# A change to a kernel

A Trainium2 kernel in Tile for eight cores. Each change is traced through the code before it is run; then its result is given, and at the end why.

## The inputs

From the reference program:

~~~python
kernel_name = 'mk_decoder_postln_d1_seqx_r4_1db7b8'
~~~

The reference program's inputs, by name, type and shape, before any split over the cores:

~~~text
x: bfloat16 [8, 512, 256]
ctx_1024: bfloat16 [8, 512, 256]
L0_attn_Wq: bfloat16 [256, 256]
L0_attn_Wkv: bfloat16 [256, 512]
L0_attn_q_g: bfloat16 [16]
L0_attn_q_b: bfloat16 [16]
L0_attn_k_g: bfloat16 [16]
L0_attn_k_b: bfloat16 [16]
L0_attn_Wwin: bfloat16 [256, 32]
L0_attn_bwin: bfloat16 [32]
L0_attn_Wout: bfloat16 [256, 256]
L0_ffn_router_w: bfloat16 [8, 256]
L0_ffn_expert_w1: bfloat16 [8, 1024, 256]
L0_ffn_expert_w2: bfloat16 [8, 256, 1024]
~~~

## The kernel

This version passes the check below.

~~~python
import concourse.bass as bass
import concourse.tile as tile
from concourse import mybir
from concourse.libnrt import PhysicalAddress, get_dma_mask_from_physical, logical_to_physical_core_id
F32 = mybir.dt.float32
BF = mybir.dt.bfloat16
AF = mybir.ActivationFunctionType
OP = mybir.AluOpType
AX = mybir.AxisListType
CORES = ("core_a", "core_b", "hbm")
NW = 17
KB = 48
EPS = 1e-5
def input_shard_spec():
    return {"x": (CORES, None, None), "ctx_1024": (CORES, None, None)}
def kernel(tc, ins, outs):
    nc = tc.nc
    ins = {k: (v[:] if len(v.shape) == 1 else v[:, :] if len(v.shape) == 2 else v[:, :, :]) for k, v in ins.items()}
    x = ins["x"].flatten_outer_dims()
    ctx = ins["ctx_1024"].flatten_outer_dims()
    out = outs[0][:, :, :]
    V, S, G, T, SY = nc.vector, nc.scalar, nc.gpsimd, nc.tensor, nc.sync
    with tc.sbuf_pool(name="cst", bufs=1) as C, \
         tc.sbuf_pool(name="wk", bufs=2) as W, \
         tc.psum_pool(name="ps", bufs=1) as PS, \
         tc.tile_pool(name="dr", bufs=1, space=bass.MemoryType.DRAM) as DR:
        class Banks:
            def __init__(self, banks):
                self.use(banks)
            def use(self, banks):
                self.banks, self.n = banks, 0
            def __call__(self, dt=F32):
                b = self.banks[self.n % len(self.banks)]
                self.n += 1
                return PS.tile([128, 512] if dt == F32 else [128, 1024], dt, tag=f"b{b}", name=f"b{b}")
        ps = Banks(list(range(8)))
        class Pinned:
            def __init__(self, engine):
                self.engine = engine
            def __getattr__(self, name):
                call = getattr(self.engine, name)
                return lambda *a, **k: tc.keep_in_program_order(call(*a, **k))
        V, S, T, SY = Pinned(nc.vector), Pinned(nc.scalar), Pinned(nc.tensor), Pinned(nc.sync)
        xT = C.tile([128, 2, 512], BF, name="xT")
        SY.dma_start(out=xT[:], in_=x[:, :], transpose=True)
        wkv = C.tile([128, 2, 512], BF, name="wkv")
        nc.scalar.dma_start(out=wkv[:], in_=ins["L0_attn_Wkv"].rearrange("(k p) n -> p k n", p=128))
        wwin = C.tile([128, 2, 32], BF, name="wwin")
        nc.scalar.dma_start(out=wwin[:], in_=ins["L0_attn_Wwin"].rearrange("(k p) n -> p k n", p=128))
        bwin = C.tile([1, 32], BF, name="bwin")
        nc.scalar.dma_start(out=bwin[:], in_=ins["L0_attn_bwin"].unsqueeze(0))
        wq = C.tile([128, 2, 256], BF, name="wq")
        SY.dma_start(out=wq[:], in_=ins["L0_attn_Wq"].rearrange("(k p) n -> p k n", p=128))
        gb4 = C.tile([16, 4], BF, name="gb4")
        with nc.allow_non_contiguous_dma(reason="four 16-vectors"):
            for i, nm in enumerate(["k_g", "k_b", "q_g", "q_b"]):
                SY.dma_start(out=gb4[:, i:i + 1], in_=ins["L0_attn_" + nm].unsqueeze(1))
        ident = C.tile([128, 128], BF, name="ident")
        V.memset(ident[:], 1.0)
        G.affine_select(ident[:], ident[:], pattern=[[-1, 128]], compare_op=OP.is_equal, fill=0.0, base=0, channel_multiplier=1)
        every = C.tile([128, 8, 4, 256], BF, name="every")
        flat = every[:].rearrange("p r t n -> p (r t n)")
        vr = flat[:, 0:2176].rearrange("p (b n) -> p b n", b=16)
        z = flat[:, 2176:3328].bitcast(F32).rearrange("p (t w h) -> p t w h", t=4, w=9)
        neg = flat[:, 3328:4096]
        lnc = flat[:, 4096:5120].bitcast(F32)
        rsc = flat[:, 5120:5632]
        ones = C.tile([128, 128], BF, name="ones")
        V.memset(ones[:], 1.0)
        busy = Banks([7])()
        for _ in range(32):
            T.matmul(busy[:, 0:128], ones[:], ones[:], start=True, stop=True)
        V.memset(neg, -1e9)
        bm = C.tile([128, 8, 16], BF, name="bm")
        V.memset(bm[:], 1.0 / 16)
        G.affine_select(bm[:], bm[:], pattern=[[-16, 8], [0, 16]], compare_op=OP.is_ge, fill=0.0, base=0, channel_multiplier=1)
        G.affine_select(bm[:], bm[:], pattern=[[16, 8], [0, 16]], compare_op=OP.is_ge, fill=0.0, base=15, channel_multiplier=-1)
        bmf = bm[:].rearrange("p a b -> p (a b)")
        cm = C.tile([128, 128], BF, name="cm")
        V.tensor_sub(cm[:], ident[:], bmf)
        epsc = C.tile([128, 1], F32, name="epsc")
        V.memset(epsc[:], EPS)
        nhalf = C.tile([128, 1], F32, name="nhalf")
        V.memset(nhalf[:], -0.5)
        rr = C.tile([128, 9], F32, name="rr")
        G.iota(rr[:], pattern=[[1, 9]], base=0, channel_multiplier=0, allow_small_or_imprecise_dtypes=True)
        bmc = C.tile([128, 32], BF, name="bmc")
        V.memset(bmc[:], 0.0)
        V.tensor_copy(bmc[:, 0:8], bm[:, :, 0])
        ex = C.tile([128, 4, 128], BF, name="ex")
        for n in range(4):
            V.tensor_copy(ex[:, n].rearrange("p (a b) -> p a b", a=8), ident[:, 32 * n:32 * n + 8].unsqueeze(2).broadcast_to([128, 8, 16]))
        hm = C.tile([128, 4], F32, name="hm")
        V.tensor_add(hm[:], bm[:, 0:4, 0], bm[:, 4:8, 0])
        V.tensor_scalar(hm[:], hm[:], 16.0, None, OP.mult)
        rep = C.tile([16, 8, 16], BF, name="rep")
        V.tensor_copy(rep[:], ident[0:16, 0:16].unsqueeze(1).broadcast_to([16, 8, 16]))
        zr = C.tile([8, 16, 17], BF, name="zr")
        V.memset(zr[:], 0.0)
        V.memset(zr[:, :, 16], 1.0)
        km = C.tile([128, 2, 4, 528], BF, name="km")
        V.memset(km[:, :, :, 0:8], 0.0)
        V.memset(km[:, :, :, 520:528], 0.0)
        vs = C.tile([128, 4, 2, 8, 17], BF, name="vs")
        V.memset(vs[:, :, :, :, 16], 1.0)
        eb = C.tile([128, 4, 16, 64], BF, name="eb")
        (G.memset(eb[:].rearrange("p a b c -> p (a b c)").bitcast(F32), 0.0))
        tiny = C.tile([128, 1], F32, name="tiny")
        S.activation(tiny[:], ones[:, 0:1], AF.Silu)
        pd = DR.tile([512, KB * 16], BF, name="pd")
        vd = DR.tile([528, 272], BF, name="vd")
        for t in range(4):
            S.dma_start(out=pd[t * 128:(t + 1) * 128, :], in_=neg)
        SY.dma_start(out=vd[0:8, :], in_=zr[:].rearrange("p h d -> p (h d)"))
        SY.dma_start(out=vd[520:528, :], in_=zr[:].rearrange("p h d -> p (h d)"))
        ctxT = C.tile([128, 2, 512], BF, name="ctxT")
        SY.dma_start(out=ctxT[:], in_=ctx[:, :], transpose=True)
        xtok = C.tile([128, 4, 256], BF, name="xtok")
        SY.dma_start(out=xtok[:], in_=x.rearrange("(t p) n -> p t n", p=128))
        ctok = C.tile([128, 4, 256], BF, name="ctok")
        SY.dma_start(out=ctok[:], in_=ctx.rearrange("(t p) n -> p t n", p=128))
        wout = C.tile([128, 2, 256], BF, name="wout")
        SY.dma_start(out=wout[:], in_=ins["L0_attn_Wout"].rearrange("(k p) n -> p k n", p=128))
        rw8 = C.tile([8, 256], BF, name="rw8")
        SY.dma_start(out=rw8[:], in_=ins["L0_ffn_router_w"])
        qn = C.tile([128, 2, 512], BF, name="qn")
        hbuf = C.tile([128, 2, 8, 256], BF, name="hbuf")
        hb2 = hbuf[:].rearrange("p a b c -> p a (b c)")
        cen, tm = [hb2[:, i].rearrange("p (n s) -> p n s", n=4) for i in range(2)]
        sqs = {}
        def project(i, c):
            wt = (wkv, wq)[i]
            p = ps()
            for k in range(2):
                T.matmul(p[:], wt[:, k, c * 128: (c + 1) * 128], xT[:, k, :], start=(k == 0), stop=(k == 1))
            s_ = W.tile([128, 512], BF, tag="silu", name="silu", bufs=4)
            S.activation(s_[:], p[:], AF.Silu)
            return s_
        def center(n, s_):
            pc = ps()
            T.matmul(pc[:], cm[:], s_[:], start=True, stop=True)
            if n < 2:
                V.tensor_copy(cen[:, n], pc[:])
            else:
                S.activation(cen[:, n], pc[:], AF.Copy)
            sq = W.tile([128, 512], BF, tag="sq", name="sq", bufs=4)
            V.tensor_tensor(sq[:], cen[:, n], cen[:, n], OP.mult)
            sqs[n] = sq
        sk = [project(0, c) for c in range(2)]
        pw = ps()
        for t in range(4):
            for k in range(2):
                T.matmul(pw[:, t * 32:(t + 1) * 32], xT[:, k, t * 128:(t + 1) * 128], wwin[:, k, :], start=(k == 0), stop=False)
            T.matmul(pw[:, t * 32:(t + 1) * 32], ones[0:1, :], bwin[:], start=False, stop=True)
        wp = C.tile([128, 4, 32], F32, name="wp")
        S.activation(wp[:], pw[:, 0:128].rearrange("p (t n) -> p t n", t=4), AF.Silu)
        sq_ = [project(1, c) for c in range(2)]
        th = C.tile([128, 4, 32], F32, name="th")
        S.activation(th[:], wp[:], AF.Tanh, scale=0.5)
        center(0, sk[0])
        wid = C.tile([128, 4, 16], F32, name="wid")
        V.tensor_scalar(wid[:], th[:, :, 0:16], 4.0, 4.5, OP.mult, OP.add)
        shp = C.tile([128, 4, 16], F32, name="shp")
        V.tensor_scalar(shp[:], th[:, :, 16:32], 4.75, 5.25, OP.mult, OP.add)
        pen = C.tile([128, 4, NW, 16], BF, name="pen")
        pb = C.tile([128, 4, KB, 16], BF, name="pb")
        def slopes(t):
            zt = z[:, t:t + 2]
            V.tensor_tensor(zt, wid[:, t:t + 2].unsqueeze(2).broadcast_to([128, 2, 9, 16]),
                            rr[:].unsqueeze(1).unsqueeze(3).broadcast_to([128, 2, 9, 16]), OP.subtract)
            V.tensor_tensor(zt, zt, shp[:, t:t + 2].unsqueeze(2).broadcast_to([128, 2, 9, 16]), OP.mult)
        def penalties(t):
            V.tensor_scalar(pen[:, t:t + 2, 8:17], z[:, t:t + 2], -1.0, 5000.0, OP.add, OP.mult)
            V.tensor_copy(pen[:, t:t + 2, 0:8], pen[:, t:t + 2, 16:8:-1])
            for u in (t, t + 1):
                dst = bass.AP(pd.tensor, pd.offset + u * 128 * KB * 16, [[32 * KB * 16, 4], [(KB + 1) * 16, 32], [1, NW * 16]])
                SY.dma_start(out=dst, in_=pen[:, u].rearrange("p w h -> p (w h)"))
        def band(t):
            SY.dma_start(out=pb[:, t:t + 2].rearrange("p t k h -> p t (k h)"), in_=pd[t * 128:(t + 2) * 128, :].rearrange("(t p) n -> p t n", p=128))
        slopes(0)
        center(1, sk[1])
        center(2, sq_[0])
        S.activation(z[:, 0:2], z[:, 0:2], AF.Tanh, scale=0.5)
        center(3, sq_[1])
        penalties(0)
        slopes(2)
        for t in range(0, 4, 2):
            p = ps()
            for j in range(2):
                for k in range(2):
                    T.matmul(p[:, j * 256:(j + 1) * 256], xT[:, k, (t + j) * 128:(t + j + 1) * 128], wkv[:, k, 256:512], start=(k == 0), stop=(k == 1))
            for j in range(2):
                S.activation(vs[:, t + j, :, :, 0:16].rearrange("p i j d -> p j i d"),
                             p[:, j * 256:(j + 1) * 256].rearrange("p (j i d) -> p j i d", j=8, i=2), AF.Silu)
        SY.dma_start(out=vd[8:520, :].rearrange("(t p) n -> p t n", p=128), in_=vs[:].rearrange("p t i j d -> p t (i j d)"))
        band(0)
        for i in range(2):
            vsrc = bass.AP(vd.tensor, vd.offset + 136 * i, [[272, KB], [32 * 272, 16], [1, 136]])
            SY.dma_start(out=vr[64 * i:64 * i + KB], in_=vsrc)
        gbf = C.tile([128, 4], F32, name="gbf")
        pg = ps()
        T.matmul(pg[:, 0:4], rep[:].rearrange("p a b -> p (a b)"), gb4[:], start=True, stop=True)
        V.tensor_scalar(gbf[:, 2:4], pg[:, 2:4], 0.25, None, OP.mult)
        V.tensor_copy(gbf[:, 0:2], pg[:, 0:2])
        bh = C.tile([128, 4], F32, name="bh")
        V.tensor_scalar(bh[:], hm[:], gbf[:, 1:2], None, OP.mult)
        pv = ps()
        for n in range(4):
            T.matmul(pv[32 * n:32 * n + 32, :], bmc[:], sqs[n][:], start=True, stop=True)
        S.activation(lnc, pv[:], AF.Ln, bias=epsc[:])
        def ranged(lo, hi, banks):
            w = hi - lo
            ps = Banks(banks)
            S.activation(rsc[:, lo:hi], lnc[:, lo:hi], AF.Exp, scale=-0.5)
            for c in range(2):
                pr = ps()
                for i in range(2):
                    n = 2 * i + c
                    T.matmul(pr[:, i * w:(i + 1) * w], ex[:, n, :], rsc[:, lo:hi], start=True, stop=True)
                for i in range(2):
                    n = 2 * i + c
                    V.scalar_tensor_tensor(tm[:, n, lo:hi], pr[:, i * w:(i + 1) * w], gbf[:, 2 * i:2 * i + 1], cen[:, n, lo:hi], OP.mult, OP.mult)
                for v in (2, 3, 0, 1):
                    if v == 2 or (v == 1 and lo == 0):
                        S.activation(km[:, c, v, 8 + lo:8 + hi], tm[:, c, lo:hi], AF.Identity, bias=bh[:, v:v + 1], scale=hm[:, v:v + 1])
                    else:
                        (G if v == 3 else V).tensor_scalar(km[:, c, v, 8 + lo:8 + hi], tm[:, c, lo:hi], gbf[:, 1:2], hm[:, v:v + 1], OP.add, OP.mult)
                V.tensor_scalar(qn[:, c, lo:hi], tm[:, 2 + c, lo:hi], gbf[:, 3:4], None, OP.add)
        ranged(0, 144, [5, 6])
        S.activation(z[:, 2:4], z[:, 2:4], AF.Tanh, scale=0.5)
        penalties(2)
        band(2)
        V, S, T, SY = nc.vector, nc.scalar, nc.tensor, nc.sync
        w1T = C.tile([128, 8, 2, 1024], BF, name="w1T")
        w2T = C.tile([128, 8, 8, 256], BF, name="w2T")
        for e in range(8):
            for dst, nm in ((w1T, "w1"), (w2T, "w2")):
                d = SY.dma_start(out=dst[:, e], in_=ins["L0_ffn_expert_" + nm][e], transpose=True)
                tc.keep_in_program_order(d)
        cneg = C.tile([128, 128], BF, name="cneg")
        G.memset(cneg[:], 0.0)
        G.affine_select(cneg[:], cneg[:], pattern=[[-1, 128]], compare_op=OP.is_ge, fill=-1e10, base=0, channel_multiplier=1)
        rw = C.tile([128, 2, 8], F32, name="rw")
        rwm = C.tile([8, 1], F32, name="rwm")
        V.tensor_reduce(rwm[:], rw8[:], AX.X, OP.add)
        V.tensor_scalar(rwm[:], rwm[:], 1.0 / 256, None, OP.mult)
        rwc = C.tile([8, 256], F32, name="rwc")
        V.tensor_scalar(rwc[:], rw8[:], rwm[:], None, OP.subtract)
        identf = C.tile([128, 128], F32, name="identf")
        G.tensor_copy(identf[:], ident[:])
        prw = ps()
        for k in range(2):
            T.transpose(prw[:, k * 8:(k + 1) * 8], rwc[:, k * 128:(k + 1) * 128], identf[0:8, 0:8])
        V.tensor_copy(rw[:], prw[:, 0:16].rearrange("p (k e) -> p k e", k=2))
        mean = C.tile([128, 128], BF, name="mean")
        G.memset(mean[:], 1.0 / 256)
        pm = ps()
        for k in range(2):
            T.matmul(pm[:], mean[:], ctxT[:, k, :], start=(k == 0), stop=(k == 1))
        for k in range(2):
            V.tensor_tensor(ctxT[:, k], ctxT[:, k], pm[:], OP.subtract)
        tri = C.tile([128, 128], BF, name="tri")
        G.memset(tri[:], 1.0)
        G.affine_select(tri[:], tri[:], pattern=[[1, 128]], compare_op=OP.is_ge, fill=0.0, base=0, channel_multiplier=-1)
        io = C.tile([128, 256], BF, name="io")
        G.iota(io[:], pattern=[[1, 256]], base=1, channel_multiplier=0, allow_small_or_imprecise_dtypes=True)
        tw = C.tile([128, 4, 8, 2], BF, name="tw")
        for j in range(2):
            G.iota(tw[:, j::2, :, 0], pattern=[[0, 2], [0, 8]], base=128 * j + 1, channel_multiplier=1, allow_small_or_imprecise_dtypes=True)
        Mk = C.tile([128, 4, 8], BF, name="Mk")
        x2h = C.tile([128, 4, 256], BF, name="x2h")
        x2l = C.tile([128, 4, 256], BF, name="x2l")
        ybuf = C.tile([128, 2, 2, 256], BF, name="ybuf")
        yT = C.tile([128, 2, 2, 256], BF, name="yT")
        G.memset(yT[:].rearrange("p a b c -> p (a b c)").bitcast(F32), 0.0)
        G.memset(ybuf[:].rearrange("p a b c -> p (a b c)").bitcast(F32), 0.0)
        mine = C.tile([128, 4, 256], BF, name="mine")
        def ln_stats(src):
            st = W.tile([128, 6], F32, tag="bst", name="bst", bufs=4)
            mv = W.tile([128, 2], F32, tag="bmv", name="bmv", bufs=4)
            V.bn_stats(st[:], src)
            V.bn_aggr(mv[:], st[:])
            r = W.tile([128, 1], F32, tag="r2", name="r2", bufs=4)
            V.tensor_scalar(r[:], mv[:, 1:2], EPS, None, OP.add)
            G.tensor_tensor(r[:], r[:], nhalf[:], OP.pow)
            return mv, r
        def norm(dst, src, mv, r, eng=V):
            eng.tensor_scalar(dst, src, mv[:, 0:1], r[:], OP.subtract, OP.mult)
        def transpose2(ps, dst, src, dt=BF):
            p = ps(dt=dt)
            for k in range(2):
                T.transpose(p[:, k * 128:(k + 1) * 128], src[:, k * 128:(k + 1) * 128], (ident if dt == BF else identf)[:])
            S.activation(dst, p[:, 0:256].rearrange("p (k n) -> p k n", k=2), AF.Copy)
        under_way = []
        busy = Banks([7])()
        def warm(*srcs):
            for src in srcs:
                T.matmul(busy[:, 0:src.shape[-1]], ident[:], src, start=True, stop=True)
        def attn(t):
            ps = Banks([2 * t, 2 * t + 1] if t < 2 else [4, 5]) if t < 3 else Banks([6, 5])
            E = eb[:, t].rearrange("p (c g j) k -> p g c j k", c=2, g=2)
            pbt = pb[:, t].rearrange("p k (c g j) -> p g c j k", c=2, g=2)
            mx = W.tile([128, 2, 8], BF, tag="mx", name="mx", bufs=4)
            scs = []
            for g in range(2):
                sc = ps()
                scs.append(sc)
                T.matmul(sc[:, 0:384].rearrange("p (c j k) -> p c j k", c=2, j=4), ident[:], pbt[:, g], start=True, stop=True)
                for c in range(2):
                    for b in range(4):
                        o = t * 128 + b * 32
                        T.matmul(sc[b * 32:(b + 1) * 32, c * 192:(c + 1) * 192].rearrange("p (j k) -> p j k", j=4),
                                 qn[64 * g:64 * g + 64, c, o:o + 32], km[64 * g:64 * g + 64, c, :, o:o + KB],
                                 start=False, stop=True, skip_group_check=True)
            for g in range(2):
                s3 = scs[g][:, 0:384].rearrange("p (h k) -> p h k", k=KB)
                V.tensor_reduce(mx[:, g], s3, AX.X, OP.max, negate=True)
                T.matmul(scs[g][:, 0:384], ident[:], mx[:, g].unsqueeze(2).broadcast_to([128, 8, KB]),
                         start=False, stop=True, skip_group_check=True)
                for c in range(2):
                    S.activation(E[:, g, c, :, 0:KB], scs[g][:, c * 192:(c + 1) * 192].rearrange("p (j k) -> p j k", j=4), AF.Exp)
                yield
            E = eb[:, t]
            pt = ps(dt=BF)
            at = W.tile([128, 8, 128], BF, tag="at", name="at", bufs=3)
            for u in range(2):
                for j in range(4 * u, 4 * u + 4):
                    T.transpose(pt[:, j * 128:(j + 1) * 128], E[:, 2 * j:2 * j + 2, :].rearrange("p a k -> p (a k)"), ident[:])
            for u in range(2):
                S.activation(at[:, 4 * u:4 * u + 4], pt[:, u * 512:u * 512 + 512].rearrange("p (j n) -> p j n", j=4), AF.Copy)
            warm(*[E[:, 8 * u:8 * u + 8, :].rearrange("p a k -> p (a k)") for u in range(2)])
            yield
            pos = [ps(), ps()]
            for j in range(8):
                for i in range(2):
                    for b in range(4):
                        T.matmul(pos[i][b * 32:(b + 1) * 32, j * 17:(j + 1) * 17], at[64 * i:64 * i + KB, j, b * 32:(b + 1) * 32],
                                 vr[64 * i:64 * i + KB, 4 * t + b, j * 17:(j + 1) * 17], start=True, stop=True)
            yield
            warm(at[:, 0:4].rearrange("p j n -> p (j n)"))
            ri = W.tile([128, 2, 8], F32, tag="ri", name="ri", bufs=4)
            ob = W.tile([128, 8, 2, 16], BF, tag="ob", name="ob", bufs=4)
            for i in range(2):
                po3 = pos[i][:, 0:136].rearrange("p (h d) -> p h d", d=17)
                V.reciprocal(ri[:, i], po3[:, :, 16])
                V.tensor_tensor(ob[:, :, i], po3[:, :, 0:16], ri[:, i].unsqueeze(2).broadcast_to([128, 8, 16]), OP.mult)
            yield
            oT = W.tile([128, 2, 128], BF, tag="oT", name="oT", bufs=4)
            transpose2(ps, oT[:], ob[:].rearrange("p j i d -> p (j i d)"))
            pz = ps()
            for c in range(2):
                T.matmul(pz[:, 0:256], oT[:, c, :], wout[:, c, :], start=(c == 0), stop=(c == 1))
            yield
            tz = W.tile([128, 256], F32, tag="tz", name="tz", bufs=2)
            S.activation(tz, pz[:, 0:256], AF.Tanh, scale=0.5)
            V.scalar_tensor_tensor(tz, tz, 1.0, pz[:, 0:256], OP.add, OP.mult)
            y1 = W.tile([128, 256], F32, tag="y1", name="y1", bufs=3)
            V.scalar_tensor_tensor(y1[:], tz, 0.5, xtok[:, t, :], OP.mult, OP.add)
            yield
            y1b = W.tile([128, 256], BF, tag="y1b", name="y1b", bufs=4)
            S.activation(y1b[:], y1[:], AF.Copy)
            y1T = W.tile([128, 2, 128], BF, tag="y1T", name="y1T", bufs=4)
            transpose2(ps, y1T[:], y1b[:])
            warm(y1b[:], y1b[:])
            mv, r = ln_stats(y1[:])
            yield
            n = (t + 1) * 128
            pq = ps()
            for k in range(2):
                T.matmul(pq[:, 0:n], y1T[:, k, :], ctxT[:, k, 0:n], start=(k == 0), stop=False)
            T.matmul(pq[:, n - 128:n], ident[:], cneg[:], start=False, stop=True)
            warm(y1T[:].rearrange("p k n -> p (k n)"))
            ss = W.tile([128, 1], F32, tag="ss", name="ss", bufs=4)
            m = W.tile([128, 1], F32, tag="m", name="m", bufs=4)
            V.tensor_reduce(m[:], pq[:, 0:n], AX.X, OP.max, negate=True)
            r16 = W.tile([128, 1], F32, tag="r16", name="r16", bufs=4)
            V.tensor_scalar(r16[:], r[:], 1.0 / 16, None, OP.mult)
            V.tensor_tensor(m[:], m[:], r16[:], OP.mult)
            yield
            P = W.tile([128, 512], BF, tag="P", name="P", bufs=3)
            S.activation(P[:, 0:n], pq[:, 0:n], AF.Exp, bias=m[:], scale=r16[:], accum_out=ss[:])
            x1 = W.tile([128, 256], F32, tag="x1", name="x1", bufs=4)
            nb = W.tile([128, 1], F32, tag="nb", name="nb", bufs=4)
            V.scalar_tensor_tensor(nb[:], mv[:, 0:1], -1.0, r[:], OP.mult, OP.mult)
            S.activation(x1[:], y1[:], AF.Identity, bias=nb[:], scale=r[:])
            yield
            pt = ps(dt=BF)
            for i in range(t + 1):
                T.transpose(pt[:, i * 128:(i + 1) * 128], P[:, i * 128:(i + 1) * 128], ident[:])
            PT = W.tile([128, 512], BF, tag="PT", name="PT", bufs=2)
            S.activation(PT[:, 0:n], pt[:, 0:n], AF.Copy)
            warm(P[:, 0:n])
            def keep_hot(n):
                if t in (1, 2) or t == 3 and not len(passed) < 4 and not under_way:
                    warm(*[PT[:, 0:256]] * n)
            passed.add(t)
            if len(passed) == 4:
                S.activation(W.tile([128, 1], BF, tag="gl", name="gl")[:], PT[:, n - 1:n], AF.Gelu)
            pa = ps()
            for i in range(t + 1):
                T.matmul(pa[:, 0:256], PT[:, i * 128:(i + 1) * 128], ctok[:, i, :], start=(i == 0), stop=(i == t))
            keep_hot(5)
            yield
            y2 = W.tile([128, 256], F32, tag="y2", name="y2", bufs=2)
            V.reciprocal(ss[:], ss[:])
            V.scalar_tensor_tensor(y2[:], pa[:, 0:256], ss[:], x1[:], OP.mult, OP.add)
            yield
            y2T = W.tile([128, 2, 128], F32, tag="y2T", name="y2T", bufs=2)
            transpose2(ps, y2T[:], y2[:], F32)
            mv, r = ln_stats(y2[:])
            yield
            keep_hot(4)
            pr_ = ps()
            for k in range(2):
                T.matmul(pr_[:, 0:8], y2T[:, k, :], rw[:, k, :], start=(k == 0), stop=(k == 1))
            keep_hot(4)
            rs_ = W.tile([128, 8], F32, tag="rs_", name="rs_", bufs=4)
            V.tensor_copy(rs_[:], pr_[:, 0:8])
            m8 = W.tile([128, 8], F32, tag="m8", name="m8", bufs=4)
            V.max(m8[:], rs_[:])
            V.tensor_scalar(Mk[:, t], rs_[:], m8[:, 1:2], None, OP.is_ge)
            routed.add(t)
            dd = W.tile([128, 1], F32, tag="dd", name="dd", bufs=4)
            V.tensor_sub(dd[:], m8[:, 1:2], m8[:, 0:1])
            V.tensor_tensor(dd[:], dd[:], r[:], OP.mult)
            x2 = W.tile([128, 256], F32, tag="x2", name="x2", bufs=3)
            nb = W.tile([128, 1], F32, tag="nb2", name="nb2", bufs=2)
            V.scalar_tensor_tensor(nb[:], mv[:, 0:1], -1.0, r[:], OP.mult, OP.mult)
            S.activation(x2h[:, t], y2[:], AF.Identity, bias=nb[:], scale=r[:])
            if t < 2:
                norm(x2[:], y2[:], mv, r)
            else:
                S.activation(x2[:], y2[:], AF.Identity, bias=nb[:], scale=r[:])
            G.tensor_tensor(x2l[:, t], x2[:], x2h[:, t], OP.subtract)
            S.activation(dd[:], dd[:], AF.Tanh, scale=0.5)
            yield
            e1 = W.tile([128, 8], F32, tag="e1", name="e1", bufs=4)
            E = V if t == 1 else G
            E.tensor_scalar(e1[:], rs_[:], m8[:, 0:1], None, OP.is_equal)
            wb = W.tile([128, 1], F32, tag="wb", name="wb", bufs=4)
            E.tensor_scalar(wb[:], dd[:], 0.5, 0.5, OP.mult, OP.add)
            E.tensor_scalar(e1[:], e1[:], dd[:], None, OP.mult)
            if t == 1:
                V.scalar_tensor_tensor(tw[:, t, :, 1], Mk[:, t], wb[:], e1[:], OP.mult, OP.subtract)
            else:
                mw = W.tile([128, 8], F32, tag="mw", name="mw", bufs=2)
                G.tensor_scalar(mw[:], Mk[:, t], wb[:], None, OP.mult)
                G.tensor_tensor(tw[:, t, :, 1], mw[:], e1[:], OP.subtract)
            weighed.add(t)
            yield
        I32 = mybir.dt.int32
        ET = mybir.EngineType
        shc = C.tile([1, 4], I32, name="shc")
        for i, c in enumerate((1, 2, 128, 256)):
            G.memset(shc[:, i:i + 1], c)
        eps = Banks([0, 1, 2])
        Rs, pouts, xss, PTs = {}, {}, {}, {}
        def lists(h):
            t0, ps = 2 * h, eps
            pr = ps()
            for j in range(2):
                T.matmul(pr[0:1, 16:24], ones[:, 0:1], Mk[:, t0 + j], start=(j == 0), stop=(j == 1))
            for j in range(2):
                T.matmul(pr[:, j * 8:(j + 1) * 8], tri[:], Mk[:, t0 + j], start=True, stop=(j == 0))
                if j:
                    T.matmul(pr[:, 8:16], ones[:], Mk[:, t0], start=False, stop=True)
            cf = W.tile([1, 16], F32, tag="cf", name="cf")
            V.tensor_scalar(cf[:, 8:16], pr[0:1, 16:24], 128.0, 127.0, OP.is_gt, OP.mult)
            ci = W.tile([1, 20], I32, tag="ci", name="ci")
            V.tensor_copy(ci[:, 16:20], shc[:])
            V.tensor_scalar(ci[:, 0:8], pr[0:1, 16:24], 1.0, None, OP.max)
            V.tensor_scalar(ci[:, 8:16], cf[:, 8:16], 1.0, None, OP.add)
            R = W.tile([128, 2, 8], F32, tag="R", name="R", bufs=2)
            V.tensor_tensor(R[:], pr[:, 0:16].rearrange("p (t e) -> p t e", t=2), Mk[:, t0:t0 + 2], OP.mult)
            Rs[h] = R
            yield
            _, cnt = nc.values_load_multi_w_load_instructions(ci[:, :], engines=(ET.PE, ET.Activation, ET.DVE), min_val=1, max_val=256,
                                                              skip_runtime_bounds_check_because="the counts are clamped to 1..256")
            one, two, c128, c256 = cnt[16:20]
            for e in range(0, 8, 4):
                T.move_shape([T.shape_register(16 * h + e + i) for i in range(4)], [[(one, cnt[e + i])] for i in range(4)])
            if h:
                yield
            for e in range(0, 8, 4):
                V.move_shape([V.shape_register(8 * h + e + i) for i in range(4)], [[(one, cnt[e + i]), (c256, two)] for i in range(4)])
                S.move_shape([S.shape_register(16 * h + e + i) for i in range(4)], [[(one, cnt[e + i]), (c256, two)] for i in range(4)])
            if h:
                yield
            for e in range(0, 8, 4):
                T.move_shape([T.shape_register(16 * h + 8 + e + i) for i in range(4)], [[(one, cnt[8 + e + i])] for i in range(4)])
                S.move_shape([S.shape_register(16 * h + 8 + e + i) for i in range(4)], [[(one, cnt[8 + e + i]), (c128, two)] for i in range(4)])
            yield
        def accumulator(h):
            t0 = 2 * h
            pout = Banks([3 + 4 * h])()
            pouts[h] = pout[:].rearrange("p (t n) -> p t n", t=2)
            for i, part in enumerate((x2h, x2l)):
                tc.keep_in_program_order(T.matmul(pout[:], ident[:], part[:, t0:t0 + 2].rearrange("p t n -> p (t n)"), start=(i == 0), stop=True,
                                                  skip_group_check=i > 0))
        def experts():
            ps = eps
            fetched = []
            def dispatch(i):
                h, e = divmod(i, 8)
                rn = T.shape_register(16 * h + e)
                P = W.tile([128, 2, 256], BF, tag="Pe", name="Pe", bufs=3)
                for j in range(2):
                    V.tensor_scalar(P[:, j, :], io[:], Rs[h][:, j, e:e + 1], None, OP.is_equal)
                px = ps()
                for k in range(2):
                    for j in range(2):
                        T.matmul(px[:, k * 256:(k + 1) * 256].shape_from_register(rn), x2h[:, 2 * h + j, k * 128:(k + 1) * 128],
                                 P[:, j, :].shape_from_register(rn), start=(j == 0), stop=(j == 1))
                xs = W.tile([128, 2, 256], BF, tag="xs", name="xs", bufs=3)
                rv = V.shape_register(8 * h + e)
                c = V.tensor_copy(xs[:].shape_from_register(rv), px[:].rearrange("p (k n) -> p k n", k=2).shape_from_register(rv))
                fetched.append(c)
                pi = ps()
                for c in range(2):
                    for j in range(2):
                        T.matmul(pi[:, 2 * c:2 * c + 2], P[:, j, c * 128:(c + 1) * 128], tw[:, 2 * h + j, e, :], start=(j == 0), stop=(j == 1))
                inf = W.tile([128, 4], F32, tag="inf", name="inf", bufs=3)
                V.tensor_copy(inf[:], pi[:, 0:4])
                PT = W.tile([128, 2, 256], BF, tag="PT8", name="PT8", bufs=5)
                for c in range(2):
                    (G if c and h and i not in (11, 12) else V).tensor_scalar(PT[:, c], io[:], inf[:, 2 * c:2 * c + 1], inf[:, 2 * c + 1:2 * c + 2], OP.is_equal, OP.mult)
                xss[i], PTs[i] = xs, PT
            def up(i):
                h, e = divmod(i, 8)
                rn, ra, hb, xs = T.shape_register(16 * h + e), S.shape_register(16 * h + e), hbuf[:, e % 2], xss[i]
                for f in range(0, 8, 2):
                    p = ps()
                    for g in range(2):
                        for k in range(2):
                            T.matmul(p[:, g * 256:(g + 1) * 256].shape_from_register(rn), w1T[:, e, k, (f + g) * 128:(f + g + 1) * 128],
                                     xs[:, k, :].shape_from_register(rn), start=(k == 0), stop=(k == 1))
                    S.activation(hb[:, f:f + 2, :].shape_from_register(ra), p[:].rearrange("p (g n) -> p g n", g=2).shape_from_register(ra), AF.Gelu)
            def down(i):
                h, e = divmod(i, 8)
                rn, ra, hb, yt = T.shape_register(16 * h + e), S.shape_register(16 * h + e), hbuf[:, e % 2], yT[:, e % 2]
                py = ps()
                for k in range(2):
                    for f in range(8):
                        T.matmul(py[:, k * 256:(k + 1) * 256].shape_from_register(rn), w2T[:, e, f, k * 128:(k + 1) * 128],
                                 hb[:, f, :].shape_from_register(rn), start=(f == 0), stop=(f == 7))
                S.activation(yt[:].shape_from_register(ra), py[:].rearrange("p (k n) -> p k n", k=2).shape_from_register(ra), AF.Copy)
            def turn(i):
                h, e = divmod(i, 8)
                rt, rc, rv, yt, yb = (T.shape_register(16 * h + 8 + e), S.shape_register(16 * h + 8 + e),
                                      V.shape_register(8 * h + e), yT[:, e % 2], ybuf[:, e % 2])
                pt = ps()
                py = pt[:, 0:128].bitcast(BF)
                for k in range(2):
                    T.transpose(py[:, k * 128:(k + 1) * 128], yt[:, k, 0:128], ident[:])
                p1 = pt[:, 256:512]
                for k in range(2):
                    T.matmul(p1[:, k * 128:(k + 1) * 128].shape_from_register(rt), yt[:, k, 128:256], ident[:].shape_from_register(rt), start=True, stop=True)
                V.tensor_copy(yb[:, 0], py)
                S.activation(yb[:, 1].rearrange("p (k n) -> p k n", k=2).shape_from_register(rc),
                             p1.rearrange("p (k n) -> p k n", k=2).shape_from_register(rc), AF.Copy)
            def combine(i):
                h, e = divmod(i, 8)
                rc, yb, PT = T.shape_register(16 * h + 8 + e), ybuf[:, e % 2], PTs[i]
                for j in range(2):
                    T.matmul(pouts[h][:, j], PT[:, 0, j * 128:(j + 1) * 128], yb[:, 0], start=False, stop=True, skip_group_check=True)
                for j in range(2):
                    for k in range(2):
                        T.matmul(pouts[h][:, j, k * 128:(k + 1) * 128].shape_from_register(rc), PT[:, 1, j * 128:(j + 1) * 128],
                                 yb[:, 1, k * 128:(k + 1) * 128].shape_from_register(rc), start=False, stop=True, skip_group_check=True)
            def finish_(h):
                st = W.tile([128, 2, 6], F32, tag="fst", name="fst", bufs=2)
                mv = W.tile([128, 2, 2], F32, tag="fmv", name="fmv", bufs=2)
                r = W.tile([128, 2], F32, tag="fr", name="fr", bufs=2)
                nb = W.tile([128, 1], F32, tag="fnb", name="fnb", bufs=2)
                for j in range(2):
                    V.bn_stats(st[:, j], pouts[h][:, j])
                for j in range(2):
                    V.bn_aggr(mv[:, j], st[:, j])
                V.tensor_scalar(r[:], mv[:, :, 1], EPS, None, OP.add)
                G.tensor_tensor(r[:], r[:], nhalf[:].broadcast_to([128, 2]), OP.pow)
                last = W.tile([128, 256], F32, tag="last", name="last", bufs=1)
                S.activation(last[:], pouts[h][:, 1], AF.Copy)
                yield
                yield
                V.scalar_tensor_tensor(nb[:], mv[:, 1, 0:1], -1.0, r[:, 1:2], OP.mult, OP.mult)
                pin = tc.keep_in_program_order
                pin(S.activation(mine[:, 2 * h + 1, :], last[:], AF.Identity, bias=nb[:], scale=r[:, 1:2]))
                pin(V.tensor_scalar(mine[:, 2 * h, :], pouts[h][:, 0], mv[:, 0, 0:1], r[:, 0:1], OP.subtract, OP.mult))
                yield
            with tc.high_priority():
                dispatch(0)
            with tc.issue_after(fetched[0].ins):
                dispatch(1)
            with tc.high_priority():
                up(0)
            yield
            under_way.append(1)
            pre, end = None, None
            for i in range(16):
                if {2, 3} <= ready and len(ps.banks) == 3:
                    ps.banks = [0, 1, 2, 4, 5, 6]
                if i + 2 < 16:
                    with tc.issue_after(fetched[i].ins):
                        dispatch(i + 2)
                    yield
                if i + 1 < 16:
                    up(i + 1)
                    yield
                if i > 1:
                    if i in (2, 10):
                        accumulator(i // 8)
                    combine(i - 2)
                    yield
                if i:
                    turn(i - 1)
                    yield
                down(i)
                yield
                if pre is None and i >= 2:
                    while not {2, 3} <= ready:
                        yield
                    pre = lists(1)
                    next(pre)
                elif pre is not None:
                    next(pre, None)
                if i == 3:
                    tc.keep_in_program_order(nc.vector.memset(every[0:1, 0, 0, 0:1], 0.0))
                if i == 9:
                    end = finish_(0)
                if end is not None:
                    next(end, None)
            combine(14)
            turn(15)
            yield
            combine(15)
            yield
            yield from finish_(1)
        def run(gens):
            live = list(gens)
            while live:
                for g in list(live):
                    if next(g, "end") == "end":
                        live.remove(g)
        def delayed(g, n):
            for _ in range(n):
                yield
            yield from g
        ready, passed, routed, weighed = set(), set(), set(), set()
        def tile_(t):
            yield from attn(t)
            ready.add(t)
        def moe():
            while not {0, 1} <= routed:
                yield
            yield from lists(0)
            while not ({0, 1} <= weighed and len(passed) == 4):
                yield
            yield from experts()
        def ranges():
            for i, (lo, hi) in enumerate(((144, 328), (328, 512))):
                ranged(lo, hi, [2 + 2 * i, 3 + 2 * i])
                yield
            G.memset(hbuf[:].rearrange("p a b c -> p (a b c)").bitcast(F32), 0.0)
        m = moe()
        run([tile_(0), ranges(), delayed(tile_(1), 1), m, delayed(tile_(2), 3), m, delayed(tile_(3), 4), m])
        CH = [list(range(8))]
        ENG = [mybir.EngineType.SP, mybir.EngineType.Activation, mybir.EngineType.Pool]
        pid = nc.partition_id(engines=ENG)
        with tc.collective(replica_groups=CH, shared_outs=[every[:]], sems=5) as cc:
            for h in range(2):
                inc = [0] * 4
                for arm in tc.SwitchCoreId([mybir.EngineType.Pool], n=128):
                    r = arm.logical % 8
                    dst = logical_to_physical_core_id(arm.logical - r, arm.node_id_4, trn_type="TRN2")
                    mask = get_dma_mask_from_physical(arm.pa.phys, dst)
                    to = PhysicalAddress.from_phys(dst)
                    cc.remote_dma(every[:, r, 2 * h:2 * h + 2], mine[:, 2 * h:2 * h + 2, :], remote_sem=cc.sems[h * (1 + r // 2)],
                                  pid=to.pnc, routing_id=to.rid, dma_engine_mask=mask)
                    inc[r // 2] += bin(mask).count("1") if arm.logical < 8 else 0
                o = out.rearrange("r (t p) n -> p r t n", p=128)
                with tc.If(pid == 0):
                    if h == 0:
                        cc.wait_inc(cc.sems[0], sum(inc), acquire=[every[:, :, 0:2]])
                        for t in range(2):
                            SY.dma_start(out=o[:, :, t], in_=every[:, :, t, :])
                    else:
                        for q in range(4):
                            cc.wait_inc(cc.sems[1 + q], inc[q], acquire=[every[:, 2 * q:2 * q + 2, 2:4]])
                            for t in range(2, 4):
                                (SY, S)[q % 2].dma_start(out=o[:, 2 * q:2 * q + 2, t], in_=every[:, 2 * q:2 * q + 2, t, :])
~~~

## The check

Each version is built for the chip and then run in the instruction-level simulator with its race detector on. The run must end, and the outputs must be finite and agree with the reference within bounds. A version can fail by a data race, a semaphore race, a deadlock, NaN or inf, wrong values, a read of memory that it has not written, or a refusal by the build. The simulator fills memory that was never written with NaN and refuses most reads of bytes that still belong to an earlier tile. Tile gives a tile its slot at its first write; tiles of one tag take their slots in the order in which the code first writes them, while other ready work may be reordered; a deadlock over slots is found when the kernel is built.

## Change 1, to the kernel above

~~~diff
--- before.py
+++ after.py
@@ -662,7 +662,7 @@
                 yield
             G.memset(hbuf[:].rearrange("p a b c -> p (a b c)").bitcast(F32), 0.0)
         m = moe()
-        run([tile_(0), ranges(), delayed(tile_(1), 1), m, delayed(tile_(2), 3), m, delayed(tile_(3), 4), m])
+        run([tile_(0), delayed(ranges(), 1), delayed(tile_(1), 2), m, delayed(tile_(2), 3), m, delayed(tile_(3), 4), m])
         CH = [list(range(8))]
         ENG = [mybir.EngineType.SP, mybir.EngineType.Activation, mybir.EngineType.Pool]
         pid = nc.partition_id(engines=ENG)
~~~

### Trace

1. Diff, one hunk, in the `run([...])` list: `ranges()` becomes `delayed(ranges(), 1)` and `delayed(tile_(1), 1)` becomes `delayed(tile_(1), 2)`. No shape, index, bank list or tag is edited. What moves is the code order of the second and third `ranged` calls (banks 2, 3 and 4, 5; `km`, `qn`, `tm`, `rsc`), the `hbuf` memset, every instruction of tile 1 (banks 2, 3, 7 and the `W` tags), and `lists(0)` and the experts, which wait for tile 1.

2. Rounds. `delayed(g, n)` yields n times, so g first runs in round n+1. Tile 0 runs stage s in round s; tile 1 now in s+2 (formerly s+1); tile 2 in s+3; tile 3 in s+4. Ranges now run in rounds 2 and 3, with the `hbuf` memset in round 4.

3. Are `km` and `qn` still written before they are read? Tile 0 reads `km` up to o+KB = 96+48 = 144, and `ranged(0, 144, [5, 6])` filled 8..152. Tile 1 reads up to 224+48 = 272, and the range 144..328 (columns to 336) is written in round 2, before round 3. Tile 2 reads up to 400, in round 4; the range 328..512 is written in round 3. Tile 3 follows in round 5. The edge columns 520:528 are memset early. All covered.

4. Banks: `ranged(lo, hi, [2 + 2 * i, 3 + 2 * i])` uses b2, b3 in round 2, ahead of tile 1 in round 3, and b4, b5 in round 3, ahead of tile 2 in round 4. Each tag therefore still passes from ranges to tile. The `hbuf` memset in round 4 follows the last use of `cen` and `tm`, and `up(0)` comes far later.

5. Stages of `attn`, by counting yields: scores 1 and 2, `at` 3, `pos` 4, `ob` 5, `pz` 6, `y1` 7, first `ln_stats` 8, `pq` 9, `P` 10, `PT` and `pa` 11, `y2` 12, `y2T` 13, router 14, `tw` 15. For `bst`, `bmv` and `r2` (bufs=4), the first statistics fall in rounds 8, 10, 11, 12 and the second from round 13; tile 0's first set was last read in stage 10. No conflict there.

6. `PT` has `bufs=2`, and its life is longer than stage 11, because `keep_hot` closes over it: `warm(*[PT[:, 0:256]] * n)` runs in stage 11 with n=5 and twice in stage 14 with n=4, for t in (1, 2). First writes come in rounds 11 (tile 0), 13 (tile 1), 14 (tile 2) and 15 (tile 3). Tile 0 takes one slot and tile 1 the other. Tile 2 reuses tile 0's, which is free once its stage 11 reads are done. Tile 3 needs tile 1's slot or tile 2's.

7. When does tile 1 last read its `PT`? In stage 14: now round 16, formerly round 15. Tile 2's last read is in round 17. Formerly, round 15 ran `tile_(1)` ahead of `tile_(3)` in the list, so tile 1's last read just preceded tile 3's first write. Now tile 3's `S.activation(PT[:, 0:n], ...)` is coded in round 15 while both slots still have readers in rounds 16 and 17.

8. Could reordering save it, letting tile 1's stage 14 matmuls run before tile 3's `PT` is written? These matmuls write `busy[:, 0:256]`, the one bank 7 tile that every `warm` writes. In round 15 tile 3 calls `keep_hot(5)` with t == 3. Adding 3 to `passed` makes four, and `under_way` is empty, since experts need `weighed` to hold 1, which is stage 15 of tile 1, round 17. So five matmuls read tile 3's `PT` and write `busy[:, 0:256]`.

9. The write-after-write dependency on `busy` puts tile 1's round 16 `keep_hot` behind tile 3's round 15 `keep_hot`. That one waits for tile 3's `PT`, which waits for a slot, which waits for tile 1's round 16 reads (or tile 2's of round 17, which also write `busy` later). The ring closes on both slots. No other slot of this tag exists, and `PT8` is a separate tag.

10. Remaining places: `lists(0)` begins in round 16 on bank 0, after tile 0's last PSUM use; experts begin in round 17 on banks 1 and 2, after tile 1's `pr_` of round 16. Other tags used once per tile keep the order 0, 1, 2, 3; `tz`, `y2`, `y2T` end their reads within a stage or two, before the next owner needs the slot.

11. Weighing: data coverage and banks hold, but the `PT` slots and the order on `busy` form a cycle independent of timing. The forecast is a slot deadlock, found when the kernel is built.

Verdict before the run: it deadlocks (chance of passing: 4 in 100).

### Result

The version deadlocked.

~~~text
concourse.bass_interp.DeadlockException: Deadlock detected!
Tile b5_1259 (needed by I-1260, InstMatmult from kernel.py::292) is waiting for a slot of tag 'b5' (without tag= or offset=, a tile's tag is its name) of pool 'ps' (bufs=1); all of that tag's slots are held by b5_1198.
Tile PT_1203 (needed by I-1204, InstActivation from kernel.py::391) is waiting for a slot of tag 'PT' (without tag= or offset=, a tile's tag is its name) of pool 'wk' (bufs=2); all of that tag's slots are held by PT_1104, PT_1157.
If the tiles on a line above must be live at the same time, raise bufs= for their tag or give some of them another tag.
Core 0, ins I-1207, InstActivation from kernel.py::398 deadlocked waiting for instruction I-1204, InstActivation from kernel.py::391 to complete in instruction I-1207
Core 0, ins I-1209, InstMatmult from kernel.py::401 deadlocked waiting for instruction I-1204, InstActivation from kernel.py::391 to complete in instruction I-1209
Core 0, ins I-1210, InstMatmult from kernel.py::401 deadlocked waiting for instruction I-1204, InstActivation from kernel.py::391 to complete in instruction I-1210
Core 0, ins I-1210, InstMatmult from kernel.py::401 deadlocked waiting for instruction I-1209, InstMatmult from kernel.py::401 to start in instruction I-1210
Core 0, ins I-1211, InstMatmult from kernel.py::401 deadlocked waiting for instruction I-1210, InstMatmult from kernel.py::401 to start in instruction I-1211
Core 0, ins I-1213, InstMatmult from kernel.py::298 deadlocked waiting for instruction I-1204, InstActivation from kernel.py::391 to complete in instruction I-1213
Core 0, ins I-1214, InstMatmult from kernel.py::298 deadlocked waiting for instruction I-
~~~

## Trying a fix

Steps 6 to 9 found this fault: PT_1203, written by I-1204, is tile 3's PT; PT_1104 and PT_1157 are tile 1's and tile 2's. b5_1259 only follows, since b5_1198 awaits its reader I-1204. The repair tried here supplies a third slot.

~~~diff
--- before.py
+++ after.py
@@ -388,5 +388,5 @@
             for i in range(t + 1):
                 T.transpose(pt[:, i * 128:(i + 1) * 128], P[:, i * 128:(i + 1) * 128], ident[:])
-            PT = W.tile([128, 512], BF, tag="PT", name="PT", bufs=2)
+            PT = W.tile([128, 512], BF, tag="PT", name="PT", bufs=3)
             S.activation(PT[:, 0:n], pt[:, 0:n], AF.Copy)
             warm(P[:, 0:n])
~~~

With three slots, tile 3 takes tile 0's, whose last reads are coded in round 11, so the ring opens. SBUF grows by 1024 bytes per partition; a count of the printed tiles gives about 210,700 of about 212,800, which fits. `y2`, with two slots, is the next tightest: tile 3 writes it in round 16, but tile 1's last reads come earlier in that round. The space total is the main risk, and a small one. Chance of passing: 91 in 100.

The patched version passed the check.

The run confirms that a third `PT` slot is enough: the b5 wait went with it, no second fault showed, and the extra 1024 bytes fit. It does not confirm the counted space total, and the patched version was not run on a chip. The patch cures the fault for the check, keeps every delay of the change and gives up only that space. Letting the stage 14 `keep_hot` read `y1T`, which has four slots, is another place to mend, untested, so a third slot is not the only possible repair.

## Why change 1 failed

The deciding rule, from the check's text, is that a tile takes a slot of its tag at its first write, so a slot must be free by then without waiting for anything ordered after that write. Before the change, tile 1's last `PT` read and tile 3's first write shared round 15. `tile_(1)` stands ahead of `tile_(3)` in the list, so the read was coded first; only that list order protected two slots.

On a chip. The build stops while the instructions are being ordered, so no program exists and nothing reaches a chip.

The trace in hindsight. Steps 6 to 9 decided it, and they hold: the `PT` life through `keep_hot`, rounds 16 and 17 against 15, and the order on `busy`. Step 10 left out tag b5, shared by tiles 2 and 3, but their order on it was the same in the passing kernel, and the patched version passed with it untouched. The `busy` link of step 9 rests on a dependency that the printed part of the message does not reach. The pass fits it without testing it alone, since a third slot removes the wait that starts the ring.

To carry over. When a change shifts the delays of interleaved generators, list for each tag with fewer slots than tiles the round of every first write and of the last read, including reads made through closures such as `keep_hot`, and check that each slot's last read is coded before the next owner's first write, or, where it is coded later, that nothing orders it after that write.
